# A change to a kernel

A Trainium2 kernel in Tile for eight cores. Each change is traced through the code before it is run; then its result is given, and at the end why.

## The inputs

From the reference program:

~~~python
kernel_name = 'mk_adaln_d1_jaxref_r8_e8062f'
~~~

The reference program's inputs, by name, type and shape, before any split over the cores:

~~~text
L0_attn_src: bfloat16 [4, 1024, 128]
L0_attn_ln1_g: bfloat16 [128]
L0_attn_ln1_b: bfloat16 [128]
L0_attn_ln2_g: bfloat16 [128]
L0_attn_ln2_b: bfloat16 [128]
L0_attn_W1: bfloat16 [128, 512]
L0_attn_b1: bfloat16 [512]
L0_attn_W2: bfloat16 [512, 128]
L0_attn_b2: bfloat16 [128]
L0_ffn_gate_w: bfloat16 [8, 128]
L0_ffn_w1: bfloat16 [8, 512, 128]
L0_ffn_b1: bfloat16 [8, 512]
L0_ffn_w2: bfloat16 [8, 128, 512]
L0_ffn_b2: bfloat16 [8, 128]
L0_ffn_sw1: bfloat16 [512, 128]
L0_ffn_sb1: bfloat16 [512]
L0_ffn_sw2: bfloat16 [128, 512]
L0_ffn_sb2: bfloat16 [128]
L0_c: bfloat16 [4, 128]
L0_wmod: bfloat16 [128, 768]
~~~

## The kernel

This version passes the check below.

~~~python
import numpy as np
import ml_dtypes
from concourse import bass, mybir
from concourse.libnrt import (
    PhysicalAddress,
    get_dma_mask_from_physical,
    logical_to_physical_core_id,
)
BF = mybir.dt.bfloat16
F32 = mybir.dt.float32
I32 = mybir.dt.int32
ACT = mybir.ActivationFunctionType
OP = mybir.AluOpType
AX = mybir.AxisListType
ET = mybir.EngineType
def input_shard_spec():
    return {
        "L0_attn_src": (("core_a", "core_b"), None, None),
        "L0_c": (("core_a", "core_b"), None),
    }
def _consts():
    ident = np.eye(128, dtype=np.float32)
    a = np.arange(128)[:, None]
    b = np.arange(64)[None, :]
    band = ((b <= a) & (a <= b + 64)).astype(np.float32)
    perm = np.zeros((2, 128, 128), np.float32)
    nsum = np.zeros((2, 128, 128), np.float32)
    for t in range(2):
        for gg in range(2):
            for r in range(32):
                perm[t, 32 * (2 * t + gg) + r, 64 * gg + r] = 1.0
            for i in range(4):
                head = 4 * (2 * t + gg) + i
                nsum[t, 8 * head : 8 * head + 8, 64 * gg + 32 + i] = -1.0
    mean = np.eye(128, dtype=np.float32)
    mean[127, :] = -1.0
    mean[:, 127] = 0.0
    wide = np.concatenate([ident, band, -1.0e30 * (1.0 - band), perm[0], perm[1], nsum[0], nsum[1], mean], axis=1)
    r = np.arange(128)
    cols = np.zeros((128, 12), np.float32)
    for gg in range(2):
        for i in range(4):
            q = r - 64 * gg
            cols[:, 4 * gg + i] = ((q >= 8 * i) & (q < 8 * i + 8)) | (q == 32 + i)
    q = r % 64
    cols[:, 8] = q < 32
    cols[:, 9] = (q >= 32) & (q < 36)
    cols[:, 10] = r < 127
    cols[:, 11] = r == 127
    par = np.zeros((2, 128, 10), np.float32)
    for h in range(2):
        t = 64 * np.arange(8)[None, :] + np.arange(128)[:, None]
        ok = (t >= 32) & (t < 544)
        if h == 1:
            ok |= t < 32
        else:
            ok |= t >= 544
        par[h, :, :8] = ok
        par[h, :, 8] = h
        par[h, :, 9] = 1 - h
    wide = np.concatenate([wide.astype(ml_dtypes.bfloat16), cols.view(ml_dtypes.bfloat16)], axis=1)
    return wide, par.reshape(256, 10)
def kernel(tc, ins, outs):
    nc = tc.nc
    V, S, G, T, Y = nc.vector, nc.scalar, nc.gpsimd, nc.tensor, nc.sync
    out = outs[0]
    wide_np, par_np = _consts()
    wide_d = nc.inline_tensor(wide_np, name="k_wide")
    par_d = nc.inline_tensor(par_np, name="k_par")
    x = ins["L0_attn_src"].rearrange("b s d -> (b s) d")
    pid = V.partition_id()
    hb = pid % 2
    with (
        tc.sbuf_pool(name="sb", bufs=1) as sb,
        tc.psum_pool(name="ps", bufs=1) as ps,
    ):
        BUFS = {"big": 2, "hd": 2, "o": 1, "y": 1, "tp0": 1, "tp1": 1}
        def bank(shape, tag, dt=F32):
            return ps.tile(shape, dt, name="ps_" + tag, tag=tag, bufs=BUFS[tag])
        def tp_tile(h, shape):
            return bank(shape, "tp%d" % h, BF)
        xm = sb.tile([128, 4, 128], BF, name="xm")
        xnh = sb.tile([128, 128], BF, name="xnh")
        ones = sb.tile([128, 128], BF, name="ones")
        xa = sb.tile([128, 8, 128], BF, name="xa")
        xh = sb.tile([64, 128], BF, name="xh")
        par2 = sb.tile([128, 2, 10], F32, name="par2")
        par = sb.tile([128, 10], F32, name="par")
        wide = sb.tile([128, 920], BF, name="wide")
        kc = sb.tile([128, 10], F32, name="kc")
        onec = sb.tile([128, 1], BF, name="onec")
        SEL = sb.tile([128, 2, 2, 128], BF, name="SEL")
        ccol = sb.tile([128, 1], BF, name="ccol")
        wmod = sb.tile([128, 768], BF, name="wmod")
        rst = sb.tile([128, 128], BF, name="rst")
        bz = sb.tile([128, 9, 512], BF, name="bz")
        zero = sb.tile([128, 512], BF, name="zero")
        b2a = sb.tile([128, 128], BF, name="b2a")
        b2r = sb.tile([128, 128], BF, name="b2r")
        g2b = sb.tile([128, 2, 128], BF, name="g2b")
        W1 = sb.tile([128, 512], BF, name="W1")
        W2 = sb.tile([128, 4, 128], BF, name="W2")
        w1T = sb.tile([128, 9, 512], BF, name="w1T")
        w2T = sb.tile([128, 4, 9, 128], BF, name="w2T")
        every = sb.tile([128, 7, 2, 2, 128], BF, name="every")
        G.memset(kc[:, 0:1], float(np.exp(-1.0)))
        G.memset(kc[:, 1:2], 1e-5)
        G.memset(kc[:, 2:4], -0.5)
        for k, v in enumerate((1.0, 0.0, 1.0, 0.0, 1.44, 0.09)):
            G.memset(kc[:, 4 + k : 5 + k], v)
        G.memset(onec[:], 1.0)
        G.memset(xnh[:], 0.0)
        for t_ in (b2a, b2r, rst):
            G.memset(t_[:], 0.0)
        V.memset(bz[:], 0.0)
        G.memset(zero[:], 0.0)
        G.memset(ones[:], 1.0)
        G.memset(SEL[:], 0.0)
        S.preload_act_table_set("natural_log_exp_and_others")
        def row(name):
            return ins[name].rearrange("(a d) -> a d", a=1)
        Y.dma_start(out=xa[:], in_=x.rearrange("(i p) d -> p i d", p=128))
        Y.dma_start(out=xh[:], in_=x[480:544, :])
        Y.dma_start(out=par2[:], in_=par_d.rearrange("(h p) n -> p h n", h=2))
        S.dma_start(out=ccol[:], in_=ins["L0_c"].rearrange("a (p o) -> p (a o)", o=1))
        S.dma_start(out=wmod[:], in_=ins["L0_wmod"][:, :])
        S.dma_start(out=wide[:], in_=wide_d[:, :])
        def load_w1(lo, hi):
            src = ins["L0_ffn_sw1"][:, :] if lo == 8 else ins["L0_ffn_w1"][lo:hi].rearrange("e f d -> (e f) d")
            Y.dma_start_transpose(out=w1T[:, lo:hi, :].rearrange("p e f -> p (e f)").unsqueeze(1), in_=src)
        def load_w2(lo, hi):
            src = ins["L0_ffn_sw2"][:, :] if lo == 8 else ins["L0_ffn_w2"][lo:hi].rearrange("e d f -> (e d) f")
            Y.dma_start_transpose(out=w2T[:, :, lo:hi, :].rearrange("p c e d -> p c (e d)"), in_=src)
        load_w1(8, 9)
        load_w1(0, 2)
        Y.dma_start(out=bz[127:128, 8, :], in_=row("L0_ffn_sb1"))
        Y.dma_start(out=bz[127:128, 0:8, :], in_=ins["L0_ffn_b1"].rearrange("(a e) f -> a e f", a=1))
        load_w2(8, 9)
        Y.dma_start(out=g2b[:, 0, :], in_=ins["L0_attn_ln2_g"][:].partition_broadcast(128))
        Y.dma_start(out=g2b[:, 1, :], in_=ins["L0_attn_ln2_b"][:].partition_broadcast(128))
        Y.dma_start(out=b2a[0:8, :], in_=ins["L0_ffn_b2"][:, :])
        Y.dma_start(out=b2a[8:9, :], in_=row("L0_ffn_sb2"))
        Y.dma_start(out=b2r[0:1, :], in_=row("L0_attn_b2"))
        Y.dma_start(out=rst[0:1, :], in_=row("L0_attn_ln1_g"))
        Y.dma_start(out=rst[1:2, :], in_=row("L0_attn_ln1_b"))
        Y.dma_start(out=rst[2:10, :], in_=ins["L0_ffn_gate_w"][:, :])
        Y.dma_start(out=rst[10:14, :], in_=ins["L0_attn_b1"].rearrange("(c p) -> c p", p=128))
        Y.dma_start(out=W1[:], in_=ins["L0_attn_W1"][:, :])
        Y.dma_start(out=W2[:], in_=ins["L0_attn_W2"].rearrange("(c p) d -> p c d", p=128))
        load_w2(0, 2)
        load_w1(2, 8)
        load_w2(2, 8)
        cols = wide[:, 896:920].bitcast(F32)
        mean = wide[:, 768:896]
        ident = wide[:, 0:128]
        band = wide[:, 128:192]
        negb = wide[:, 192:256]
        perm = [wide[:, 256:384], wide[:, 384:512]]
        nsum = [wide[:, 512:640], wide[:, 640:768]]
        def rstd(out_, var):
            S.activation(out=out_, in_=var, func=ACT.Ln, bias=kc[0 : out_.shape[0], 1:2])
            S.activation(out=out_, in_=out_, func=ACT.Exp, scale=-0.5)
        def stats(mv, src, name):
            p = src.shape[0]
            st = sb.tile([128, 6], F32, name=name)
            V.bn_stats(out=st[0:p, :], in_=src)
            V.bn_aggr(out=mv, in_=st[0:p, :])
        th = sb.tile([128, 1], F32, name="th")
        sil = sb.tile([128, 3], BF, name="sil")
        mv1 = sb.tile([128, 5, 2], F32, name="mv1")
        rs1 = sb.tile([128, 5], F32, name="rs1")
        nm1 = sb.tile([128, 5], F32, name="nm1")
        st1 = sb.tile([128, 5, 6], F32, name="st1")
        xn = sb.tile([128, 4, 128], BF, name="xn")
        cs = sb.tile([128, 4], F32, name="cs")
        halo = sb.tile([128, 2, 2], F32, name="halo")
        lim = sb.tile([128, 2], F32, name="lim")
        okb = sb.tile([128, 2], BF, name="okb")
        oki = sb.tile([1, 1], I32, name="oki")
        hT = [sb.tile([128, 320], BF, name="hT%d" % h) for h in range(2)]
        sq = [sb.tile([128, 256], BF, name="sq%d" % h) for h in range(2)]
        rows = sb.tile([128, 2, 128], F32, name="rows")
        arow = sb.tile([128, 2, 128], F32, name="arow")
        G.tensor_tensor(out=th[:], in0=kc[:, 0:1], in1=ccol[:], op=OP.pow)
        def warm(n, w=512, tag="hd"):
            wp = bank([128, 512], tag)
            for _ in range(n):
                T.matmul(wp[:, 0:w], lhsT=zero[:, 0:128], rhs=zero[:, 0:w], start=True, stop=True)
        with tc.manual_schedule(engines={ET.DVE, ET.Activation, ET.PE}):
            V.memset(mv1[:, 4, :], 1.0)
            V.tensor_copy(out=xm[:], in_=xa[:, bass.ds(hb * 4, 4), :])
            V.bn_stats(out=st1[:, 0, :], in_=xm[:, 0, :])
            V.bn_stats(out=st1[:, 1, :], in_=xm[:, 1, :])
            V.tensor_scalar(out=th[:], in0=th[:], scalar1=1.0, scalar2=None, op0=OP.add)
            V.bn_stats(out=st1[0:64, 4, :], in_=xh[:])
            V.reciprocal(out=th[:], in_=th[:])
            V.bn_stats(out=st1[:, 2, :], in_=xm[:, 2, :])
            V.tensor_tensor(out=sil[:, 0:1], in0=ccol[:], in1=th[:], op=OP.mult)
            V.tensor_tensor(out=th[:], in0=ccol[:], in1=th[:], op=OP.mult)
            V.bn_stats(out=st1[:, 3, :], in_=xm[:, 3, :])
            V.tensor_tensor(out=th[:], in0=th[:], in1=sil[:, 0:1], op=OP.subtract)
            V.bn_aggr(out=mv1[:, 0, :], in_=st1[:, 0, :])
            V.bn_aggr(out=mv1[:, 1, :], in_=st1[:, 1, :])
            V.tensor_copy(out=sil[:, 1:2], in_=th[:])
            V.bn_aggr(out=mv1[0:64, 4, :], in_=st1[0:64, 4, :])
            V.bn_aggr(out=mv1[:, 2, :], in_=st1[:, 2, :])
            V.tensor_tensor(out=sil[:, 2:3], in0=th[:], in1=sil[:, 1:2], op=OP.subtract)
            V.bn_aggr(out=mv1[:, 3, :], in_=st1[:, 3, :])
            rstd(rs1[:], mv1[:, :, 1])
            modp = bank([128, 4], "o")
            for k, src in enumerate((1, 0, 4, 3)):
                for q in range(3):
                    T.matmul(modp[:, k : k + 1], lhsT=wmod[:, 128 * src : 128 * src + 128], rhs=sil[:, q : q + 1], start=(q == 0), stop=(q == 2))
            V.tensor_copy(out=par[:], in_=par2[:, bass.ds(hb, 1), :].rearrange("p a n -> p (a n)"))
            V.scalar_tensor_tensor(out=nm1[:], in0=mv1[:, :, 0], scalar=-1.0, in1=rs1[:], op0=OP.mult, op1=OP.mult)
            V.tensor_scalar(out=xn[:, 0, :], in0=xm[:, 0, :], scalar1=mv1[:, 0, 0:1], scalar2=rs1[:, 0:1], op0=OP.subtract, op1=OP.mult)
            V.tensor_scalar(out=xn[:, 1, :], in0=xm[:, 1, :], scalar1=mv1[:, 1, 0:1], scalar2=rs1[:, 1:2], op0=OP.subtract, op1=OP.mult)
            for i in (2, 3):
                S.activation(out=xn[:, i, :], in_=xm[:, i, :], func=ACT.Identity, scale=rs1[:, i : i + 1], bias=nm1[:, i : i + 1])
            V.tensor_tensor(out=cs[:], in0=modp[:], in1=kc[:, 4:8], op=OP.add)
            V.tensor_scalar(out=xnh[0:64, :], in0=xh[:], scalar1=mv1[0:64, 4, 0:1], scalar2=rs1[0:64, 4:5], op0=OP.subtract, op1=OP.mult)
            V.tensor_tensor(out=lim[:], in0=cs[:, 0:2], in1=cs[:, 0:2], op=OP.mult)
            V.tensor_tensor(out=okb[:], in0=lim[:], in1=kc[:, 8:10], op=OP.is_le)
            Mx = sb.tile([128, 128], BF, name="Mx")
            G.tensor_scalar(out=Mx[:], in0=mean, scalar1=cs[:, 2:3], scalar2=None, op0=OP.mult)
            G.tensor_copy(out=Mx[:, 127:128], in_=cs[:, 3:4])
            for s_ in range(2):
                V.tensor_scalar(out=halo[:, s_, :], in0=cs[:, 0:2], scalar1=par[:, 8 + s_ : 9 + s_], scalar2=None, op0=OP.mult)
            okp = bank([128, 1], "y")
            tp = tp_tile(0, [128, 640])
            tph = tp[:, 512:640]
            for i in range(2):
                T.transpose(tp[:, 128 * i : 128 * i + 128], xn[:, i, :], ident)
            T.transpose(tph, xnh[:], ident)
            T.transpose(tp[:, 256:384], xn[:, 2, :], ident)
            T.matmul(okp[:], lhsT=okb[:, 0:1].to_broadcast([128, 128]), rhs=onec[:], start=True, stop=False)
            T.matmul(okp[:], lhsT=okb[:, 1:2].to_broadcast([128, 128]), rhs=onec[:], start=False, stop=True)
            T.transpose(tp[:, 384:512], xn[:, 3, :], ident)
            warm(2)
            tphs = tph[:, bass.ds(32 - hb * 32, 32)]
            V.tensor_copy(out=oki[:], in_=okp[0:1, :])
            V.tensor_scalar(out=hT[0][:, 32:320], in0=tp[:, 0:288], scalar1=cs[:, 0:1], scalar2=cs[:, 1:2], op0=OP.mult, op1=OP.add)
            V.tensor_scalar(out=hT[0][:, 0:32], in0=tphs, scalar1=halo[:, 0, 0:1], scalar2=halo[:, 0, 1:2], op0=OP.mult, op1=OP.add)
            V.tensor_tensor(out=sq[0][:], in0=hT[0][:, 32:288], in1=hT[0][:, 32:288], op=OP.mult)
            S.activation(out=sq[1][:], in_=tp[:, 256:512], func=ACT.Square, scale=cs[:, 0:1], bias=cs[:, 1:2])
            S.activation(out=hT[1][:, 0:288], in_=tp[:, 224:512], func=ACT.Identity, scale=cs[:, 0:1], bias=cs[:, 1:2])
            ops0 = [bank([128, 320], "big") for _ in range(2)]
            for t in range(2):
                T.matmul(ops0[t][:], lhsT=perm[t], rhs=hT[0][:], start=True, stop=False)
            warm(1, 256)
        def fold(e, tag):
            wp = bank([128, 512], tag)
            T.matmul(wp[:], lhsT=Mx[:], rhs=w1T[:, e, :], start=True, stop=True)
            return wp
        def fold2(e, tag):
            wp = bank([128, 512], tag)
            T.matmul(wp[:], lhsT=ident, rhs=bz[:, e, :], start=True, stop=False)
            T.matmul(wp[:], lhsT=Mx[:], rhs=w1T[:, e, :], start=False, stop=True)
            return wp
        def folded2(e, wp):
            S.copy(out=w1T[:, e, :], in_=wp[:])
        def folded(e, wp):
            V.tensor_tensor(out=w1T[:, e, :], in0=wp[:], in1=bz[:, e, :], op=OP.add)
        okr = nc.values_load(oki[0:1, 0:1], engines=[ET.PE, ET.DVE, ET.Pool], min_val=0, max_val=256)
        with tc.If(okr < 256):
            hm = sb.tile([128, 16], F32, name="hm")
            V.tensor_reduce(out=hm[:], in_=ident.rearrange("p (h d) -> p h d", d=8), axis=AX.X, op=OP.add)
            neg = sb.tile([128, 192], F32, name="neg")
            G.memset(neg[:], 0.0)
            G.affine_select(out=neg[:], in_=neg[:], pattern=[[1, 192]], compare_op=OP.is_ge, fill=-3.0e38, base=0, channel_multiplier=-1)
            G.affine_select(out=neg[:], in_=neg[:], pattern=[[-1, 192]], compare_op=OP.is_ge, fill=-3.0e38, base=64, channel_multiplier=1)
            for h in range(2):
                for i in range(2):
                    mx = sb.tile([128, 16], F32, name="mx", tag="mx", bufs=2)
                    for hd in range(16):
                        hq = sb.tile([128, 128], BF, name="hq", tag="hq", bufs=2)
                        V.tensor_scalar(out=hq[:], in0=hT[h][:, 32 + 128 * i : 160 + 128 * i], scalar1=hm[:, hd : hd + 1], scalar2=None, op0=OP.mult)
                        sc = bank([128, 192], "hd")
                        T.matmul(sc[:], lhsT=hq[:], rhs=hT[h][:, 128 * i : 128 * i + 192], start=True, stop=True)
                        sm = sb.tile([128, 192], F32, name="sm", tag="sm", bufs=2)
                        V.tensor_tensor(out=sm[:], in0=sc[:], in1=neg[:], op=OP.add)
                        V.tensor_reduce(out=mx[:, hd : hd + 1], in_=sm[:], axis=AX.X, op=OP.max)
                    mf = sb.tile([128, 16, 8], BF, name="mf", tag="mf", bufs=2)
                    V.memset(mf[:], 0.0)
                    V.tensor_copy(out=mf[:, :, 0], in_=mx[:])
                    mt = tp_tile(1, [128, 128])
                    T.transpose(mt[:], mf[:].rearrange("p h d -> p (h d)"), ident)
                    V.tensor_copy(out=sq[h][:, 128 * i : 128 * i + 128], in_=mt[:])
        mv2 = [sb.tile([128, 2, 2], F32, name="mv2%d" % h) for h in range(2)]
        KA = [sb.tile([128, 2, 320], BF, name="KA%d" % h) for h in range(2)]
        QR = [sb.tile([128, 2, 256], BF, name="QR%d" % h) for h in range(2)]
        QX = [sb.tile([128, 2, 8, 256], BF, name="QX%d" % h) for h in range(2)]
        VW = [sb.tile([128, 4, 16, 9], BF, name="VW%d" % h) for h in range(2)]
        def keys(h, t, src):
            S.activation(out=KA[h][:, t, :], in_=src[:], func=ACT.Identity, scale=cols[:, 8:9], bias=cols[:, 9:10])
        def expand(h, i):
            if h == 0 and i == 7:
                S.activation(out=QX[h][:, :, i, :], in_=QR[h][:], func=ACT.Identity, scale=cols[:, i : i + 1])
            else:
                V.tensor_scalar(out=QX[h][:, :, i, :], in0=QR[h][:], scalar1=cols[:, i : i + 1], scalar2=None, op0=OP.mult)
        def values_t(h):
            tpv = tp_tile(1 - h, [128, 4, 128])
            for j in range(4):
                T.transpose(tpv[:, j, :], hT[h][:, 64 * j : 64 * j + 128], ident)
            return tpv
        def values(h, tpv):
            V.tensor_copy(out=VW[h][:, :, :, 0:8], in_=tpv[:].rearrange("p j (h d) -> p j h d", d=8))
            G.tensor_copy(out=VW[h][:, :, :, 8], in_=par[:, 4 * h : 4 * h + 4].unsqueeze(2).to_broadcast([128, 4, 16]))
        def score(h, u):
            j, t = divmod(u, 2)
            big = bank([128, 8, 64], "hd" if (h, u) in ((0, 3), (0, 5), (0, 7), (1, 2)) else "big")
            pe_mask = True
            T.matmul(big[:], lhsT=KA[h][:, t, 64 * j : 64 * j + 128], rhs=QX[h][:, t, :, 64 * j : 64 * j + 64], start=True, stop=not pe_mask)
            P2 = sb.tile([128, 8, 64], BF, name="P2", tag="P2", bufs=6)
            if pe_mask:
                T.matmul(big[:], lhsT=ident, rhs=negb.unsqueeze(1).to_broadcast([128, 8, 64]), start=False, stop=True)
                S.activation(out=P2[:], in_=big[:], func=ACT.Exp)
            else:
                P = sb.tile([128, 8, 64], BF, name="P", tag="P", bufs=3)
                S.activation(out=P[:], in_=big[:], func=ACT.Exp)
                V.tensor_tensor(out=P2[:], in0=P[:], in1=band.unsqueeze(1).to_broadcast([128, 8, 64]), op=OP.mult)
            return P2
        def weigh(h, u, P2, oT):
            j, t = divmod(u, 2)
            for i in range(4):
                pr = 4 * t + i
                T.matmul(
                    oT[:, j % 2, pr, :],
                    lhsT=P2[:, 2 * i : 2 * i + 2, :].rearrange("p a q -> p (a q)"),
                    rhs=VW[h][:, j, 2 * pr : 2 * pr + 2, :].rearrange("p a d -> p (a d)"),
                    start=True, stop=True,
                )
        def normalise(h, ti, oT):
            n = normal(h, ti, oT)
            next(n)
            return next(n)
        def normal(h, ti, oT):
            rden = sb.tile([128, 2, 8, 2], F32, name="rden%d%d" % (h, ti))
            att = sb.tile([128, 2, 8, 2, 8], BF, name="att%d%d" % (h, ti))
            o5 = oT[:].rearrange("p w a (b d) -> p w a b d", d=9)
            V.reciprocal(out=rden[:], in_=o5[:, :, :, :, 8])
            yield
            for w in range(2):
                V.tensor_tensor(out=att[:, w], in0=o5[:, w, :, :, 0:8], in1=rden[:, w].unsqueeze(3).to_broadcast([128, 8, 2, 8]), op=OP.mult)
            yield att
        def merge(h, ti, att, y1):
            T.matmul(y1[:, ti, :], lhsT=hT[h][:, 32 + 128 * ti : 160 + 128 * ti], rhs=ident, start=True, stop=False)
            for hp in range(2):
                dst = y1[:, ti, :].rearrange("p (a b d) -> p a b d", b=2, d=8)[:, :, hp, :]
                for w in range(2):
                    T.matmul(dst, lhsT=SEL[:, w, hp, :], rhs=att[:, w, :, hp, :], start=False, stop=(w == 1 and hp == 1))
            if h == 0:
                stats(mv2[h][:, ti, :], y1[:, ti, :], "st2%d%d" % (h, ti))
        def rstd2(out_, mv, name):
            if name.endswith("0"):
                return rstd(out_, mv[:, :, 1])
            ve = sb.tile([128, 2], F32, name=name)
            G.tensor_scalar(out=ve[:], in0=mv[:, :, 1], scalar1=1e-5, scalar2=None, op0=OP.add)
            G.tensor_tensor(out=out_, in0=ve[:], in1=kc[:, 2:4], op=OP.pow)
        acc = [sb.tile([128, 2, 128], F32, name="acc%d" % h) for h in range(2)]
        xT = [sb.tile([128, 256], BF, name="xT%d" % h) for h in range(2)]
        h4T = [sb.tile([128, 256], BF, name="h4T%d" % h) for h in range(2)]
        def chain(h, y1):
            rs2 = sb.tile([128, 2], F32, name="rs2%d" % h)
            rstd2(rs2[:], mv2[h], "ve2%d" % h)
            xn2 = sb.tile([128, 2, 128], BF, name="xn2%d" % h)
            yield
            tp2 = tp_tile(1, [128, 2, 128])
            for i in range(2):
                V.tensor_scalar(out=xn2[:, i, :], in0=y1[:, i, :], scalar1=mv2[h][:, i, 0:1], scalar2=rs2[:, i : i + 1], op0=OP.subtract, op1=OP.mult)
            yield
            for i in range(2):
                T.transpose(tp2[:, i, :], xn2[:, i, :], ident)
            x1T = sb.tile([128, 256], BF, name="x1T%d" % h)
            yield
            V.tensor_scalar(out=x1T[:], in0=tp2[:].rearrange("p i n -> p (i n)"), scalar1=RT[:, 0:1], scalar2=RT[:, 1:2], op0=OP.mult, op1=OP.add)
            f1 = sb.tile([128, 4, 256], BF, name="f1%d" % h)
            yield
            fb = [bank([128, 2, 256], ("hd", "tp1")[c2]) for c2 in range(2)]
            for c in (2, 0, 3, 1):
                T.matmul(fb[c // 2][:, c % 2, :], lhsT=W1[:, 128 * c : 128 * c + 128], rhs=x1T[:], start=True, stop=True)
            yield
            for c in (2, 3):
                S.activation(out=f1[:, c, :], in_=fb[1][:, c % 2, :], func=ACT.Relu, bias=BT[:, c : c + 1])
            for c in (0, 1):
                V.tensor_scalar(out=f1[:, c, :], in0=fb[0][:, c, :], scalar1=BT[:, c : c + 1], scalar2=0.0, op0=OP.add, op1=OP.max)
            yield
            y2 = bank([128, 2, 128], "hd")
            mv3 = sb.tile([128, 2, 2], F32, name="mv3%d" % h)
            st3 = sb.tile([128, 2, 6], F32, name="st3%d" % h)
            rs3 = sb.tile([128, 2], F32, name="rs3%d" % h)
            T.matmul(y2[:], lhsT=ones[:], rhs=b2r[:].unsqueeze(1).to_broadcast([128, 2, 128]), start=True, stop=False)
            for i in range(2):
                T.matmul(y2[:, i, :], lhsT=x1T[:, 128 * i : 128 * i + 128], rhs=ident, start=False, stop=False)
                for c in range(4):
                    T.matmul(y2[:, i, :], lhsT=f1[:, c, 128 * i : 128 * i + 128], rhs=W2[:, c, :], start=False, stop=(i == 1 and c == 3))
            yield
            for i in range(2):
                V.bn_stats(out=st3[:, i, :], in_=y2[:, i, :])
            for i in range(2):
                V.bn_aggr(out=mv3[:, i, :], in_=st3[:, i, :])
            rstd2(rs3[:], mv3, "ve3%d" % h)
            yn = sb.tile([128, 2, 128], F32, name="yn%d" % h)
            mv4 = sb.tile([128, 2, 2], F32, name="mv4%d" % h)
            st4 = sb.tile([128, 2, 6], F32, name="st4%d" % h)
            rs4 = sb.tile([128, 2], F32, name="rs4%d" % h)
            yield
            for i in range(2):
                V.scalar_tensor_tensor(out=yn[:, i, :], in0=y2[:, i, :], scalar=mv3[:, i, 0:1], in1=Grow[:], op0=OP.subtract, op1=OP.mult)
            yield
            for i in range(2):
                V.scalar_tensor_tensor(out=acc[h][:, i, :], in0=yn[:, i, :], scalar=rs3[:, i : i + 1], in1=xB[:, 2 * h + i, :], op0=OP.mult, op1=OP.add)
            for i in range(2):
                V.bn_stats(out=st4[:, i, :], in_=acc[h][:, i, :])
            for i in range(2):
                V.bn_aggr(out=mv4[:, i, :], in_=st4[:, i, :])
            rstd2(rs4[:], mv4, "ve4%d" % h)
            xn4 = sb.tile([128, 2, 128], BF, name="xn4%d" % h)
            yield
            tp4 = tp_tile(1, [128, 2, 128])
            for i in range(2):
                V.tensor_scalar(out=xn4[:, i, :], in0=acc[h][:, i, :], scalar1=mv4[:, i, 0:1], scalar2=rs4[:, i : i + 1], op0=OP.subtract, op1=OP.mult)
            yield
            for i in range(2):
                T.transpose(tp4[:, i, :], xn4[:, i, :], ident)
            yield
            V.tensor_scalar(out=xT[h][:], in0=tp4[:].rearrange("p i n -> p (i n)"), scalar1=cols[:, 10:11], scalar2=cols[:, 11:12], op0=OP.mult, op1=OP.add)
            V.tensor_scalar(out=h4T[h][:], in0=tp4[:].rearrange("p i n -> p (i n)"), scalar1=cs[:, 2:3], scalar2=cs[:, 3:4], op0=OP.mult, op1=OP.add)
        WE = [sb.tile([128, 2, 9], F32, name="we%d" % h) for h in range(2)]
        WET = [sb.tile([128, 2, 128], BF, name="weT%d" % h) for h in range(2)]
        WEB = [sb.tile([128, 2, 128], BF, name="web%d" % h) for h in range(2)]
        for h in range(2):
            G.memset(WEB[h][:], 0.0)
        def gate(h):
            we, weT = WE[h], WET[h]
            gp = bank([128, 2, 8], "tp0")
            for i in range(2):
                T.matmul(gp[:, i, :], lhsT=h4T[h][:, 128 * i : 128 * i + 128], rhs=gwT[:], start=True, stop=True)
            lg = sb.tile([128, 2, 8], F32, name="lg%d" % h)
            m8 = sb.tile([128, 2, 8], F32, name="m8%d" % h)
            ex = sb.tile([128, 2, 8], F32, name="ex%d" % h)
            en = sb.tile([128, 2, 8], F32, name="en%d" % h)
            den = sb.tile([128, 2], F32, name="den%d" % h)
            lr = sb.tile([128, 2, 8], F32, name="lr%d" % h)
            web = WEB[h]
            yield
            V.tensor_copy(out=lg[:], in_=gp[:])
            for i in range(2):
                V.max(out=m8[:, i, :], in_=lg[:, i, :])
            yield
            V.tensor_tensor(out=ex[:], in0=lg[:], in1=m8[:, :, 0:1].to_broadcast([128, 2, 8]), op=OP.subtract)
            S.activation(out=ex[:], in_=ex[:], func=ACT.Tanh, scale=0.5)
            V.memset(m8[:, :, 2:8], 3.0e38)
            for i in range(2):
                V.match_replace(out=lr[:, i, :], in_to_replace=m8[:, i, :], in_values=lg[:, i, :], imm_value=-3.0e38)
            yield
            V.memset(we[:, :, 8:9], 1.0)
            V.tensor_tensor(out=lr[:], in0=lr[:], in1=lg[:], op=OP.not_equal)
            yield
            V.tensor_scalar(out=en[:], in0=ex[:], scalar1=-1.0, scalar2=1.0, op0=OP.mult, op1=OP.add)
            yield
            V.reciprocal(out=en[:], in_=en[:])
            yield
            V.scalar_tensor_tensor(out=ex[:], in0=ex[:], scalar=1.0, in1=en[:], op0=OP.add, op1=OP.mult)
            yield
            V.tensor_reduce(out=den[:], in_=ex[:], axis=AX.X, op=OP.add)
            yield
            V.reciprocal(out=den[:], in_=den[:])
            yield
            V.tensor_tensor(out=ex[:], in0=ex[:], in1=den[:].unsqueeze(2).to_broadcast([128, 2, 8]), op=OP.mult)
            yield
            V.tensor_tensor(out=we[:, :, 0:8], in0=ex[:], in1=lr[:], op=OP.mult)
            V.tensor_copy(out=web[:, :, 0:9], in_=we[:])
            yield
            tpw = tp_tile(0, [128, 2, 128])
            for i in range(2):
                T.transpose(tpw[:, i, :], web[:, i, :], ident)
            yield
            V.tensor_copy(out=weT[:], in_=tpw[:])
        fin = [sb.tile([128, 2, 128], BF, name="fin%d" % h) for h in range(2)]
        order = [0, 1, 2, 8, 3, 4, 5, 6, 7]
        hids, counts = {}, {"y": 0, "h": 0}
        def hidden(h, e, part):
            if h == 0:
                if part == 0:
                    hids[h, e] = sb.tile([128, 4, 256], BF, name="hid", tag="hid", bufs=4)
                hid = hids[h, e]
                hd = bank([128, 2, 256], "big")
                for u in range(2):
                    c = 2 * part + u
                    T.matmul(hd[:, u, :], lhsT=w1T[:, e, 128 * c : 128 * c + 128], rhs=xT[0][:], start=True, stop=True)
                S.activation(out=hid[:, 2 * part : 2 * part + 2, :], in_=hd[:], func=ACT.Gelu)
            else:
                hid = hids[h, e, part] = sb.tile([128, 4, 128], BF, name="hidb", tag="hidb", bufs=8)
                hd = bank([128, 4, 128], ("big", "hd")[counts["h"] // 2 % 2])
                counts["h"] += 1
                for c in range(4):
                    T.matmul(hd[:, c, :], lhsT=w1T[:, e, 128 * c : 128 * c + 128], rhs=xT[1][:, 128 * part : 128 * part + 128], start=True, stop=True)
                S.activation(out=hid[:], in_=hd[:], func=ACT.Gelu)
        yps = {}
        odd = sb.tile([128, 2, 128], F32, name="odd")
        YB = dict(zip(order, ("o", "y", "o", "y", "hd", "o", "y", "tp1", "o")))
        def project(h, e, i):
            if h == 0:
                if i == 0:
                    yps[e] = bank([128, 2, 128], YB[e])
                dst, hid = yps[e][:, i, :], hids[h, e][:, :, 128 * i : 128 * i + 128]
            else:
                yb = bank([128, 128], ("y", "tp1", "o", "tp0")[counts["y"] % 4])
                counts["y"] += 1
                dst, hid = yb[:], hids[h, e, i][:]
            for c in range(4):
                T.matmul(dst, lhsT=hid[:, c, :], rhs=w2T[:, c, e, :], start=(c == 0), stop=(c == 3 and e != 8))
            if e == 8:
                T.matmul(dst, lhsT=WET[h][:, i, :], rhs=b2a[:], start=False, stop=True)
            k = order.index(e)
            w, a = WE[h][:, i, e : e + 1], acc[h][:, i, :]
            def add():
                if h == 0 or (k not in (1, 3) or (i == 1 and k == 3)):
                    V.scalar_tensor_tensor(out=(fin if k == 8 else acc)[h][:, i, :], in0=dst, scalar=w, in1=a, op0=OP.mult, op1=OP.add)
                elif k == 1:
                    V.tensor_scalar(out=odd[:, i, :], in0=dst, scalar1=w, scalar2=None, op0=OP.mult)
                else:
                    V.scalar_tensor_tensor(out=odd[:, i, :], in0=dst, scalar=w, in1=odd[:, i, :], op0=OP.mult, op1=OP.add)
                if h == 1 and k == (4, 2)[i]:
                    V.tensor_tensor(out=a, in0=a, in1=odd[:, i, :], op=OP.add)
            return add
        def y1_tile():
            return bank([128, 2, 128], "hd")
        with tc.manual_schedule(engines={ET.DVE, ET.Activation, ET.PE}):
            for t in range(2):
                T.matmul(ops0[t][:, 32:288], lhsT=nsum[t], rhs=sq[0][:], start=False, stop=True)
            for t in range(2):
                S.copy(out=QR[0][:, t, :], in_=ops0[t][:, 32:288])
            tpvA = values_t(0)
            rowp = bank([128, 2, 128], "y")
            for k, src in enumerate((2, 5)):
                for q in range(3):
                    T.matmul(rowp[:, k, :], lhsT=sil[:, q : q + 1].to_broadcast([128, 128]), rhs=wmod[:, 128 * src : 128 * src + 128], start=(q == 0), stop=(q == 2))
            for t in range(2):
                keys(0, t, ops0[t])
            for i in range(8):
                expand(0, i)
            S.copy(out=rows[:], in_=rowp[:])
            S.activation(out=arow[:], in_=rowp[:], func=ACT.Abs)
            g1 = sb.tile([128, 2, 128], F32, name="g1")
            gbr = sb.tile([128, 128], BF, name="gbr")
            G.tensor_scalar(out=arow[:], in0=arow[:], scalar1=0.25, scalar2=None, op0=OP.max)
            G.tensor_scalar(out=g1[:], in0=rows[:], scalar1=0.0, scalar2=2.0, op0=OP.is_ge, op1=OP.mult)
            G.tensor_scalar(out=g1[:], in0=g1[:], scalar1=-1.0, scalar2=None, op0=OP.add)
            G.tensor_tensor(out=g1[:], in0=g1[:], in1=arow[:], op=OP.mult)
            G.tensor_copy(out=gbr[:], in_=g1[:, 1, :])
            for w in range(2):
                for hp in range(2):
                    G.tensor_copy(out=SEL[64 * hp : 64 * hp + 64, w, hp, 64 * w : 64 * w + 64], in_=wide[64 * hp : 64 * hp + 64, 64 * hp : 64 * hp + 64])
            Grow = sb.tile([128, 128], BF, name="Grow")
            Brow = sb.tile([128, 128], F32, name="Brow")
            G.tensor_tensor(out=Grow[:], in0=g1[:, 0, :], in1=g2b[:, 0, :], op=OP.mult)
            G.tensor_tensor(out=Brow[:], in0=g1[:, 0, :], in1=g2b[:, 1, :], op=OP.mult)
            xB = sb.tile([128, 4, 128], F32, name="xB")
            G.tensor_tensor(out=xB[:], in0=xm[:], in1=Brow[:].unsqueeze(1).to_broadcast([128, 4, 128]), op=OP.add)
            G.tensor_tensor(out=b2a[:], in0=b2a[:], in1=g1[:, 1, :], op=OP.mult)
            for e in (8, 0, 1, 2, 3, 4, 5, 6, 7):
                G.tensor_tensor(out=w2T[:, :, e, :], in0=w2T[:, :, e, :], in1=gbr[:].unsqueeze(1).to_broadcast([128, 4, 128]), op=OP.mult)
            values(0, tpvA)
            w8 = fold(8, "hd")
            w0 = fold(0, "hd")
            p, q = {}, {}
            p[0] = score(0, 0)
            V.tensor_scalar(out=hT[1][:, 288:320], in0=tphs, scalar1=halo[:, 1, 0:1], scalar2=halo[:, 1, 1:2], op0=OP.mult, op1=OP.add)
            p[1] = score(0, 1)
            ops1 = []
            for t in range(2):
                ops1.append(bank([128, 320], ("tp0", "y")[t]))
                T.matmul(ops1[t][:], lhsT=perm[t], rhs=hT[1][:], start=True, stop=False)
                T.matmul(ops1[t][:, 32:288], lhsT=nsum[t], rhs=sq[1][:], start=False, stop=True)
                V.tensor_copy(out=QR[1][:, t, :], in_=ops1[t][:, 32:288])
            folded(8, w8)
            folded(0, w0)
            p[2] = score(0, 2)
            oT0 = bank([128, 2, 8, 18], "o")
            weigh(0, 0, p[0], oT0)
            keys(1, 0, ops1[0])
            p[3] = score(0, 3)
            weigh(0, 1, p[1], oT0)
            tpb = tp_tile(1, [128, 128])
            T.transpose(tpb[:], rst[:], ident)
            RT = sb.tile([128, 2], F32, name="RT")
            BT = sb.tile([128, 4], F32, name="BT")
            gwT = sb.tile([128, 8], BF, name="gwT")
            for i in range(4):
                expand(1, i)
            p[4] = score(0, 4)
            weigh(0, 2, p[2], oT0)
            tpvB = values_t(1)
            keys(1, 1, ops1[1])
            p[5] = score(0, 5)
            weigh(0, 3, p[3], oT0)
            for i in range(4, 8):
                expand(1, i)
            V.tensor_copy(out=RT[:], in_=tpb[:, 0:2])
            V.tensor_copy(out=gwT[:], in_=tpb[:, 2:10])
            V.tensor_copy(out=BT[:], in_=tpb[:, 10:14])
            att0 = normalise(0, 0, oT0)
            p[6] = score(0, 6)
            oT1 = bank([128, 2, 8, 18], "y")
            weigh(0, 4, p[4], oT1)
            p[7] = score(0, 7)
            weigh(0, 5, p[5], oT1)
            y1A = y1_tile()
            merge(0, 0, att0, y1A)
            w1 = fold(1, "tp1")
            weigh(0, 6, p[6], oT1)
            weigh(0, 7, p[7], oT1)
            q[0] = score(1, 0)
            q[1] = score(1, 1)
            q[2] = score(1, 2)
            att1 = normalise(0, 1, oT1)
            values(1, tpvB)
            folded(1, w1)
            merge(0, 1, att1, y1A)
            w5 = fold2(5, "tp1")
            rs2 = sb.tile([128, 2], F32, name="rs20")
            rstd(rs2[:], mv2[0][:, :, 1])
            folded2(5, w5)
            w2 = fold(2, "hd")
            q[3] = score(1, 3)
            xn2 = sb.tile([128, 2, 128], BF, name="xn20")
            tp2 = tp_tile(0, [128, 2, 128])
            for i in range(2):
                V.tensor_scalar(out=xn2[:, i, :], in0=y1A[:, i, :], scalar1=mv2[0][:, i, 0:1], scalar2=rs2[:, i : i + 1], op0=OP.subtract, op1=OP.mult)
            for i in range(2):
                T.transpose(tp2[:, i, :], xn2[:, i, :], ident)
            x1T = sb.tile([128, 256], BF, name="x1T0")
            V.tensor_scalar(out=x1T[:], in0=tp2[:].rearrange("p i n -> p (i n)"), scalar1=RT[:, 0:1], scalar2=RT[:, 1:2], op0=OP.mult, op1=OP.add)
            q[4] = score(1, 4)
            oT = bank([128, 2, 8, 18], "o")
            for u in range(4):
                weigh(1, u, q[u], oT)
            f1 = sb.tile([128, 4, 256], BF, name="f10")
            fb = [bank([128, 2, 256], ("y", "tp1")[c2]) for c2 in range(2)]
            for c in (2, 0, 3, 1):
                T.matmul(fb[c // 2][:, c % 2, :], lhsT=W1[:, 128 * c : 128 * c + 128], rhs=x1T[:], start=True, stop=True)
            folded(2, w2)
            w6 = fold2(6, "hd")
            for c in (2, 3):
                S.activation(out=f1[:, c, :], in_=fb[1][:, c % 2, :], func=ACT.Relu, bias=BT[:, c : c + 1])
            for c in (0, 1):
                V.tensor_scalar(out=f1[:, c, :], in0=fb[0][:, c, :], scalar1=BT[:, c : c + 1], scalar2=0.0, op0=OP.add, op1=OP.max)
            att0 = normalise(1, 0, oT)
            folded2(6, w6)
            y2 = bank([128, 2, 128], "tp0")
            T.matmul(y2[:], lhsT=ones[:], rhs=b2r[:].unsqueeze(1).to_broadcast([128, 2, 128]), start=True, stop=False)
            for i in range(2):
                T.matmul(y2[:, i, :], lhsT=x1T[:, 128 * i : 128 * i + 128], rhs=ident, start=False, stop=False)
            mv3 = sb.tile([128, 2, 2], F32, name="mv30")
            rs3 = sb.tile([128, 2], F32, name="rs30")
            for i in range(2):
                for c in (0, 2, 1, 3):
                    T.matmul(y2[:, i, :], lhsT=f1[:, c, 128 * i : 128 * i + 128], rhs=W2[:, c, :], start=False, stop=(i == 1 and c == 3))
            q[5] = score(1, 5)
            w3 = fold2(3, "tp1")
            st3 = sb.tile([128, 2, 6], F32, name="st30")
            for i in range(2):
                V.bn_stats(out=st3[:, i, :], in_=y2[:, i, :])
            for i in range(2):
                V.bn_aggr(out=mv3[:, i, :], in_=st3[:, i, :])
            rstd(rs3[:], mv3[:, :, 1])
            folded2(3, w3)
            q[6] = score(1, 6)
            oT = bank([128, 2, 8, 18], "o")
            weigh(1, 4, q[4], oT)
            q[7] = score(1, 7)
            weigh(1, 5, q[5], oT)
            w7 = fold2(7, "y")
            yn = sb.tile([128, 2, 128], F32, name="yn0")
            mv4 = sb.tile([128, 2, 2], F32, name="mv40")
            st4 = sb.tile([128, 2, 6], F32, name="st40")
            rs4 = sb.tile([128, 2], F32, name="rs40")
            for i in range(2):
                V.scalar_tensor_tensor(out=yn[:, i, :], in0=y2[:, i, :], scalar=mv3[:, i, 0:1], in1=Grow[:], op0=OP.subtract, op1=OP.mult)
            for i in range(2):
                V.scalar_tensor_tensor(out=acc[0][:, i, :], in0=yn[:, i, :], scalar=rs3[:, i : i + 1], in1=xB[:, i, :], op0=OP.mult, op1=OP.add)
            for i in range(2):
                V.bn_stats(out=st4[:, i, :], in_=acc[0][:, i, :])
            for i in range(2):
                V.bn_aggr(out=mv4[:, i, :], in_=st4[:, i, :])
            rstd(rs4[:], mv4[:, :, 1])
            folded2(7, w7)
            dum = sb.tile([128, 2], F32, name="dum")
            S.activation(out=dum[:], in_=rs4[:], func=ACT.Gelu)
            weigh(1, 6, q[6], oT)
            weigh(1, 7, q[7], oT)
            y1B = y1_tile()
            merge(1, 0, att0, y1B)
            w4 = fold2(4, "tp1")
            folded2(4, w4)
            warm(2)
            nb = normal(1, 1, oT)
            next(nb)
            xn4 = sb.tile([128, 2, 128], BF, name="xn40")
            tp4 = tp_tile(0, [128, 2, 128])
            for i in range(2):
                V.tensor_scalar(out=xn4[:, i, :], in0=acc[0][:, i, :], scalar1=mv4[:, i, 0:1], scalar2=rs4[:, i : i + 1], op0=OP.subtract, op1=OP.mult)
                T.transpose(tp4[:, i, :], xn4[:, i, :], ident)
            att1 = next(nb)
            st2 = sb.tile([128, 2, 6], F32, name="st21")
            V.bn_stats(out=st2[:, 0, :], in_=y1B[:, 0, :])
            merge(1, 1, att1, y1B)
            V.tensor_scalar(out=xT[0][:], in0=tp4[:].rearrange("p i n -> p (i n)"), scalar1=cols[:, 10:11], scalar2=cols[:, 11:12], op0=OP.mult, op1=OP.add)
            V.tensor_scalar(out=h4T[0][:], in0=tp4[:].rearrange("p i n -> p (i n)"), scalar1=cs[:, 2:3], scalar2=cs[:, 3:4], op0=OP.mult, op1=OP.add)
            acts = []
            def accumulate(n):
                for _ in range(n):
                    acts.pop(0)()
            ga_, cb_ = gate(0), chain(1, y1B)
            units = [(e, i) for i in range(2) for e in order]
            def step(g):
                next(g, None)
            def h(k, part):
                hidden(0, order[k], part)
            def p(k, part):
                acts.append(project(0, order[k], part))
            def hb(*ks):
                for k in ks:
                    hidden(1, *units[k])
            h(0, 0)
            h(0, 1)
            V.bn_stats(out=st2[:, 1, :], in_=y1B[:, 1, :])
            for i in range(2):
                V.bn_aggr(out=mv2[1][:, i, :], in_=st2[:, i, :])
            step(cb_)
            step(ga_)
            step(ga_)
            h(1, 0)
            step(ga_)
            step(ga_)
            h(1, 1)
            step(cb_)
            step(ga_)
            step(ga_)
            p(0, 0)
            step(ga_)
            h(2, 0)
            step(cb_)
            p(0, 1)
            step(ga_)
            h(2, 1)
            step(cb_)
            step(ga_)
            p(1, 0)
            step(ga_)
            h(3, 0)
            step(cb_)
            step(ga_)
            step(cb_)
            step(ga_)
            p(1, 1)
            h(3, 1)
            step(ga_)
            step(cb_)
            accumulate(2)
            step(ga_)
            h(4, 0)
            step(cb_)
            accumulate(2)
            p(2, 0)
            h(4, 1)
            p(2, 1)
            step(cb_)
            h(5, 0)
            p(3, 0)
            accumulate(2)
            h(5, 1)
            p(3, 1)
            step(cb_)
            h(6, 0)
            accumulate(2)
            p(4, 0)
            h(6, 1)
            p(4, 1)
            h(7, 0)
            step(cb_)
            p(5, 0)
            accumulate(2)
            h(7, 1)
            p(5, 1)
            h(8, 0)
            step(cb_)
            step(cb_)
            h(8, 1)
            p(6, 0)
            gb_ = gate(1)
            hb(0)
            step(gb_)
            accumulate(2)
            p(6, 1)
            step(gb_)
            hb(1)
            step(gb_)
            p(7, 0)
            accumulate(1)
            step(gb_)
            p(7, 1)
            accumulate(1)
            step(gb_)
            step(gb_)
            hb(2)
            step(gb_)
            accumulate(1)
            step(gb_)
            hb(3)
            p(8, 0)
            step(gb_)
            accumulate(1)
            p(8, 1)
            step(gb_)
            hb(4)
            step(gb_)
            hb(5)
            acts.append(project(1, *units[0]))
            hb(6)
            acts.append(project(1, *units[1]))
            step(gb_)
            accumulate(2)
            step(gb_)
            done = 2
            for k in range(7, len(units) + 1):
                if k < len(units):
                    hb(k)
                for _ in range(2 if k - done > 2 else 1):
                    while len(acts) > 1:
                        acts.pop(0)()
                    acts.append(project(1, *units[done]))
                    done += 1
            while done < len(units):
                acts.append(project(1, *units[done]))
                acts.pop(0)()
                done += 1
            for f in acts:
                f()
        def dest(lo, hi, h, i):
            return out.rearrange("b (r h i p) d -> p (b r) h i d", r=2, h=2, p=128)[:, lo:hi, h, i, :]
        for h in range(2):
            for i in range(2):
                S.dma_start(out=dest(0, 1, h, i), in_=fin[h][:, i : i + 1, :])
        G.tensor_copy(out=every[0:1, 0, 0, 0, 0:2], in_=h4T[1][0:1, 0:2])
        with tc.collective(replica_groups=[list(range(8))], shared_outs=[every[:]], sems=3) as cc:
            for arm in tc.SwitchCoreId([ET.Pool, ET.SP], n=256):
                rank = arm.logical % 8
                par_ = arm.node_id_4 & 1
                base = arm.logical - rank
                phys = [logical_to_physical_core_id(base + r, par_, trn_type="TRN2") for r in range(8)]
                masks = [get_dma_mask_from_physical(phys[r], phys[0]) for r in range(8)]
                root = PhysicalAddress.from_phys(phys[0], node_id=arm.node_id_4)
                if rank == 0:
                    cc.wait_entry_barrier(synchronizes=[every[:]])
                inc = sum(bin(m).count("1") for m in masks[1:])
                for k, (h, tiles) in enumerate(((0, (0, 1)), (1, (0,)), (1, (1,)))):
                    ii = slice(tiles[0], tiles[-1] + 1)
                    if rank:
                        cc.remote_dma(
                            every[:, rank - 1, h, ii, :], fin[h][:, ii, :], remote_sem=cc.sems[k],
                            pid=root.pnc, routing_id=root.rid, dma_engine_mask=masks[rank],
                        )
                    else:
                        cc.wait_inc(cc.sems[k], inc, acquire=[every[:]])
                        for i in tiles:
                            Y.dma_start(out=dest(1, 8, h, i), in_=every[:, :, h, i, :])
~~~

## The check

Each version is built for the chip and then run in the instruction-level simulator with its race detector on. The run must end, and the outputs must be finite and agree with the reference within bounds. A version can fail by a data race, a semaphore race, a deadlock, NaN or inf, wrong values, a read of memory that it has not written, or a refusal by the build. The simulator fills memory that was never written with NaN and refuses most reads of bytes that still belong to an earlier tile. Tile gives a tile its slot at its first write; tiles of one tag take their slots in the order in which the code first writes them, while other ready work may be reordered; a deadlock over slots is found when the kernel is built.

## Change 1, to the kernel above

~~~diff
--- before.py
+++ after.py
@@ -262,7 +262,8 @@
         def folded(e, wp):
             V.tensor_tensor(out=w1T[:, e, :], in0=wp[:], in1=bz[:, e, :], op=OP.add)
         okr = nc.values_load(oki[0:1, 0:1], engines=[ET.PE, ET.DVE, ET.Pool], min_val=0, max_val=256)
-        with tc.If(okr < 256):
+        with tc.If(okr > 0):
+            V.tensor_scalar(out=hT[1][:, 288:320], in0=tphs, scalar1=halo[:, 1, 0:1], scalar2=halo[:, 1, 1:2], op0=OP.mult, op1=OP.add)
             hm = sb.tile([128, 16], F32, name="hm")
             V.tensor_reduce(out=hm[:], in_=ident.rearrange("p (h d) -> p h d", d=8), axis=AX.X, op=OP.add)
             neg = sb.tile([128, 192], F32, name="neg")
~~~

### Trace

1. The diff has two changed lines in one hunk.
 - `tc.If(okr < 256)` becomes `tc.If(okr > 0)`. It touches the branch register held on PE, DVE and Pool.
 - A new first instruction in the block writes `hT[1][:, 288:320]` from `tphs` (tag tp0) with `halo[:, 1, :]`, on VectorE. The later copy of that line, after `p[0] = score(0, 0)`, stays.

2. Which way does the branch go? `okb` is a 0/1 comparison on 128 partitions by 2 columns, and `okp` sums both columns against `onec`, so `okr` lies in 0..256. A value of 256 skipped the old block and enters the new one. Only zero skips the new block, and zero needs every channel to exceed both limits. The block must therefore be traced as executed code. Both bounds leave the comparison undecided at build, so it remains a runtime compare.

3. Is every byte read in the block written? The score matmul reads `hT[h][:, 128 * i : 128 * i + 192]`. For h=0, i=0 that is 0:192, and for i=1 it is 128:320; `hT[0]` has 0:32 and 32:320 written. For h=1, i=1 it is again 128:320, while ScalarE writes only `hT[1][:, 0:288]` beforehand. Without the added line, columns 288:320 would be NaN here. The added line precedes every such read in code order, and Tile's RAW edge makes PE wait. This closes.

4. Are the new line's operands ready and legal? `tphs` is a slice of `tp`, filled by `T.transpose(tph, xnh[:], ident)`; its offset is 0 or 32 inside 512:640. The same slice already feeds `hT[0][:, 0:32]` on VectorE before the block, so its DVE offset exists. `halo[:, 1, :]` comes from the `s_` loop. There is one PSUM input, a bf16 read at an element-aligned address, and the output is SBUF. The Trainium skill's PSUM page allows VectorE reads of any aligned dtype.

5. Does the tp0 bank collide or get reused? ScalarE also reads that bank for `sq[1]` and `hT[1][:, 0:288]`; Tile serialises two engines on one bank. The only bank tags opened in the block are `hd` and `tp1`. tp0's next tile is `ops1[0]`, first written after the retained `tphs` read, so the data is still there for both.

6. Can the retained write damage anything? It writes the same values to the same 32 columns. PE and VectorE reads from the block become WAR edges. Later users (`perm[t]` on `hT[1]`, `values_t(1)`) follow it.

7. Slots in the block: `sc` is written 64 times over two `hd` slots. Trip 0 takes a slot, trip 2 waits for trip 0's `sm` add, and trip 63 is alike; that add depends on nothing later. `ops0` holds both `big` slots with open groups, and no block matmul uses `big`, so their has-written bits survive. `mt` takes tp1 four times, each freed by the copy into `sq`. No cycle appears.

8. Are block values finite? `neg` keeps b>=a and b<=a+64 and fills -3.0e38 elsewhere; adding a modest score stays finite in fp32. `hm[p, hd]` is 1 for p//8 == hd. All 16 columns of `mx` are written before `mf[:, :, 0]`, and `mf` is zeroed first. The bf16 transpose has 128 unit-step columns, so its pairs are aligned.

9. Is the new `sq` right for what follows? After transpose, row 8*head holds that head's maximum and the other seven rows are zero. `nsum` has -1 on all eight rows of a head, so `ops0` rows 32+i receive -max instead of -|q|². The key rows there are 1 through `cols[:, 9:10]`, so exp receives score minus max. Any shift per query and head cancels in `rden`. Is the window matched? Query a sits at column 32+128i+a and keys start at 128i, so key minus query offset is 0..64, equal to `band`. Masked sequence-edge keys score zero and the self score is at least zero, so the denominator cannot vanish. bf16 rounding of the maximum is common to numerator and denominator.

10. Do the overwrites of `sq` order? `sq[1]` was written by ScalarE and `sq[0]` by VectorE; the block's VectorE copies are WAW, and the `nsum` matmuls read after the block. Tile places those waits. GpSimd's `neg` chain is likewise tracked before the VectorE add.

11. Weighing: the change makes the exact-max path run and supplies the one range it lacked. The riskiest access is the PE read of `hT[1][:, 128:320]`, closed by the added write to 288:320. The remaining uncertainty is how the branch's waits are generated when it is taken, which no printed line shows. The forecast is that the version passes.

Verdict before the run: it passes the check (chance of passing: 85 in 100).

### Result

The version passed the check.

## Why change 1 passed

A near version read memory that it had not written, or went out of bounds:

~~~text
concourse.bass_interp.WorkerFailure: Worker process crashed during simulation: 1 (exit code 1), 2 (exit code 1), 3 (exit code 1), 4 (exit code 1), 5 (exit code 1), 6 (exit code 1), 7 (exit code 1), 8 (exit code 1)
Worker 1 raised RuntimeError: Attempt to read data for sbuf tensor hT1_183 (id: 43) accessed memory that's partially uninitialized
(The other workers' errors are in this exception's `raised`, and on stderr.)
~~~

From that version to this one:

~~~diff
--- before.py
+++ after.py
@@ -263,5 +263,6 @@
             V.tensor_tensor(out=w1T[:, e, :], in0=wp[:], in1=bz[:, e, :], op=OP.add)
         okr = nc.values_load(oki[0:1, 0:1], engines=[ET.PE, ET.DVE, ET.Pool], min_val=0, max_val=256)
-        with tc.If(okr < 257):
+        with tc.If(okr > 0):
+            V.tensor_scalar(out=hT[1][:, 288:320], in0=tphs, scalar1=halo[:, 1, 0:1], scalar2=halo[:, 1, 1:2], op0=OP.mult, op1=OP.add)
             hm = sb.tile([128, 16], F32, name="hm")
             V.tensor_reduce(out=hm[:], in_=ident.rearrange("p (h d) -> p h d", d=8), axis=AX.X, op=OP.add)
~~~

With `okr` anywhere from 1 to 256 the block executes, and its score matmul reads `hT[h][:, 128 * i : 128 * i + 192]`. For h=1, i=1 that is columns 128 to 320. Before the block only `S.activation(out=hT[1][:, 0:288], ...)` writes `hT[1]`; the other writer of 288:320 stands after `p[0] = score(0, 0)`, later than the block. The added `V.tensor_scalar(out=hT[1][:, 288:320], ...)` fills those 32 columns ahead of the read, and Tile orders PE behind it.

The near version took the branch with `okr < 257`, always true for a value held to 0..256, and lacked that line. Its message names `hT1_183` as "partially uninitialized", which fits 288:320, the only unwritten columns. The rule is the simulator's: a matmul's read of bytes never written is refused.

The two conditions differ only at `okr` equal to 0, and the near run did enter the block, so the added write, not the condition, explains the difference in outcome. The value is not printed, but it is not 0: the starting kernel, whose block under `okr < 256` holds the same unfilled read, passes, so it skipped the block and `okr` was 256. The maxima written into `sq` shift each head's scores uniformly per query, so `rden` cancels them. The retained later write repeats the same values from `tphs`, still in the tp0 slot, before `ops1[0]` takes it.

The trace in hindsight. Step 3 decided it: 128:320 against 0:288, closed by the added write. Step 4 confirmed its operands and step 9 the arithmetic. One wording in step 3 is loose: "Without the added line, columns 288:320 would be NaN here"; the near run shows the simulator refusing the read outright. Step 6 overstates one edge: VectorE's `hq` reads stop at column 288, so of the block's reads only PE's overlap the retained write to 288:320. Counts hold: 2·2·16 = 64 trips for `sc`, four for `mt`, window offsets 0 to 64. The result settles step 11's doubt about waits when the branch is taken, as far as the simulator goes. Behaviour on the chip: not run.

To carry over. When a condition is changed so that a rarely taken block runs, check every column range it reads against writers that stand before the block or inside it ahead of the read, not writers further down the code.
